# A change to a kernel

A Trainium2 kernel in raw Bass for eight cores. Each change is traced through the code before it is run; then its result is given, and at the end why.

## The inputs

From the reference program:

~~~python
kernel_name = 'mk_vit_tower_d2_tok_img768_r4_6b2b8d'
~~~

The reference program's inputs, by name, type and shape, before any split over the cores:

~~~text
x: float32 [8, 3, 128, 128]
L0_tok_W: float32 [192, 768]
L0_tok_b: float32 [192]
L0_attn_W_Q: float32 [12, 192, 64]
L0_attn_W_K: float32 [12, 192, 64]
L0_attn_W_V: float32 [12, 192, 64]
L0_attn_W_O: float32 [768, 192]
L0_ffn_w_fc_sh: float32 [192, 192]
L0_ffn_w_proj_sh: float32 [192, 192]
L0_ffn_w1: float32 [8, 192, 192]
L0_ffn_w2: float32 [8, 192, 192]
L0_ffn_router_w: float32 [8, 192]
L0_ffn_balance_bias: float32 [8]
L1_attn_in_proj_w: float32 [768, 192]
L1_attn_out_proj_w: float32 [192, 384]
L1_attn_conv1d_w: float32 [384, 1, 4]
L1_attn_conv1d_bias: float32 [384]
L1_attn_x_proj_w: float32 [44, 384]
L1_attn_dt_proj_w: float32 [384, 12]
L1_attn_dt_proj_bias: float32 [384]
L1_attn_A_log: float32 [384, 16]
L1_attn_D: float32 [384]
L1_attn_conv1d_w_b: float32 [384, 1, 4]
L1_attn_conv1d_bias_b: float32 [384]
L1_attn_x_proj_w_b: float32 [44, 384]
L1_attn_dt_proj_w_b: float32 [384, 12]
L1_attn_dt_proj_bias_b: float32 [384]
L1_attn_A_log_b: float32 [384, 16]
L1_attn_D_b: float32 [384]
L1_ffn_Wqkv: float32 [192, 576]
L1_ffn_Wproj: float32 [192, 192]
L1_ffn_Wrouter: float32 [192, 8]
L1_ffn_W1: float32 [8, 192, 768]
L1_ffn_W2: float32 [8, 768, 192]
L1_ffn_ln1_g: float32 [192]
L1_ffn_ln1_b: float32 [192]
L1_ffn_ln2_g: float32 [192]
L1_ffn_ln2_b: float32 [192]
~~~

## The kernel

This version passes the check below. Parts that the changes do not touch are left out, as marked.

~~~python
import concourse.bass as bass
from concourse import mybir
from contextlib import ExitStack
CORES, TOK, DIM = 8, 64, 192
PATCH_K = 768 // 128
HEADS = 12
PAIRS = HEADS // 2
GROUPS = HEADS // 4
LN_EPS = 1e-5
EXPERTS = 8
EPAIRS = EXPERTS // 2
INNER, STATE, RANK, TAPS = 384, 16, 12, 4
CT = INNER // 128
UNITS = 2 * CT
HCH = 6
MASKED = -1.0e30
EULER = 2.718281828459045
UP0 = (EPAIRS * DIM + DIM // 2) // 2
UP1 = 768 // 2
SOFTMAX_CHUNKS = ((0, 1), (1, 3))
SCORE_BANKS = (0, 6)
PROB_BANKS = (0, 1, 4)
Y_BANK = 5
X_BANK, Z_BANK, CONV_BANKS = 0, 5, (2, 3)
INPUT_BANKS, RAW_BANKS = (0, 2, 4), (1, 4)
SUM_AT = ((6, 0), (6, 1), (7, 0))
SUMMED = 4
RANK_BANKS = B_BANKS = (6, 7)
DTU_PARTS = ((0, 0, 1), (0, 1, CT), (1, 0, CT))
PACKS = {
# ... lines 31 to 39 left out
ALU = mybir.AluOpType
ACT = mybir.ActivationFunctionType
AX = mybir.AxisListType
HALF_STATES = STATE // 2
DECAY_BY_ACT = {0: 0, 1: 0, 2: HALF_STATES, 3: HALF_STATES, 4: HALF_STATES, 5: STATE}
EXPONENTS_BY_POOL = 1
BY_TENSOR = ((0, 1), (0, 2), (1, 1), (1, 2))
DIAG_EARLY, DIAGS = 4, len(BY_TENSOR) * TAPS
IN_HALVES = (0, 4, 5)
Z_STEPS = {"copied": 1, "silu": 2}
BY_VECTOR = ((0, 0), (1, 0))
STATES_KEPT = 5
XP = RANK + 2 * STATE
def build_tower(nc, io, out):
    ctx = ExitStack()
    with ctx:
        def sb(name, *shape, dt=F32):
            return ctx.enter_context(nc.sbuf_tensor(name, [128, *shape], dt))
        def sem(name):
            return ctx.enter_context(nc.semaphore(name))
        PS = ctx.enter_context(nc.psum_tensor("PS", [128, 8, 512], F32))
        W = {n: sb("w_" + n, *ap.shape[1:])[0:ap.shape[0]] for n, ap in io.items() if n not in ("m1_up", "m1_down", "m_dtw")}
# ... lines 62 to 65 left out
        loaded = {n: sem("loaded_" + n) for n in W}
# ... lines 67 to 80 left out
        ident, eye_stack = W["ident"], W["eye_stack"]
# ... lines 82 to 130 left out
        xc = sb("ssm_xc", 2, CT, TOK)
        dtr = sb("ssm_dt_rank_b_c", 2, TOK)
        bt = sb("ssm_bt", 2, HALF_STATES)
        c_scratch = nc.dram_tensor("ssm_c_scratch", (2, STATE, TOK), F32).ap()
        def lent(name, *places):
            n = len(W[name].shape) - 1
            names = "abcd"[:n]
            flat = W[name][:].rearrange(f"p {' '.join(names)} -> p ({' '.join(names)})")
            return [flat[:, k * STATE * TOK:(k + 1) * STATE * TOK].rearrange("p (n t) -> p n t", t=TOK) for k in places]
# ... lines 140 to 145 left out
        sp_a, sp_c, sp_w, sp_l = (by_channel(t[:].rearrange("p j k -> p (j k)")[:, k * channels:(k + 1) * channels])
                                  for t in (qk, qkT) for k in range(2))
# ... lines 148 to 152 left out
        sp_e = [by_token(PS[:, CONV_BANKS[0], 0:CT * TOK]), by_token(PS[:, RAW_BANKS[1], CT * TOK:2 * CT * TOK])]
        sp_raw = sp_p = [raw_pairs[:, :, 0], by_token(PS[:, RAW_BANKS[1], 0:CT * TOK])]
# ... lines 155 to 176 left out
        s_spread, s_twice = sem("ln_rstd_spread"), sem("ln_rstd_twice_copied")
# ... lines 178 to 211 left out
        m_dtrc, m_btc = sem("ssm_dt_rank_b_c_copied"), sem("ssm_bt_copied")
# ... lines 213 to 215 left out
        m_sabs, m_sexp = sem("ssm_softplus_abs"), sem("ssm_softplus_exp")
        m_sw, m_ln, m_rest = sem("ssm_softplus_one_plus"), sem("ssm_softplus_ln"), sem("ssm_softplus_rest")
# ... lines 218 to 223 left out
        m_in, m_scan = sem("ssm_inputs_formed"), sem("ssm_scanned")
        m_cp, m_cvx = sem("ssm_times_c_by_pool"), sem("ssm_times_c_by_dve")
# ... lines 226 to 236 left out
        half = lambda n: slice(64 * n, 64 * n + 64)
        columns = lambda n: slice(n * DIM // 2, (n + 1) * DIM // 2)
        @block.sync
        def _(sp):
# ... lines 241 to 249 left out
            def experts(p):
                sp.dma_start(up1[p][:], io["m1_up"][p]).then_inc(up1_loaded[p], 16)
                sp.dma_start(down1[p][:], io["m1_down"][p]).then_inc(down1_loaded[p], 16)
            experts(0)
            for d in range(2):
                sp.wait_ge(m_dtrc, d + 1)
                sp.dma_start(c_scratch[d], dtr[RANK + STATE:XP, d]).then_inc(m_cout[d], 16)
                sp.wait_ge(m_cout[d], 16)
                sp.dma_start(c_all[d].rearrange("p n t -> p (n t)"),
                             c_scratch[d].rearrange("n t -> (n t)").unsqueeze(0).to_broadcast([128, STATE * TOK])).then_inc(m_call[d], 16)
            for p in range(1, EPAIRS):
                experts(p)
# ... lines 262 to 264 left out
        LN_ORDER = (0, 1, 2, 4, 3, 5)
        xn_turn = {0: 0, 1: 1, 2: 2, 4: 3, 5: 4}
        UNSCALED = (0, 1, 2)
        def halves_of(u):
            return [slice(n, n + HALF_STATES) for n in range(0, STATE - DECAY_BY_ACT[u], HALF_STATES)]
        def scans_done(u, part=1):
            return sum(2 if v in IN_HALVES else 1 for v in range(u)) + (part + 1 if u in IN_HALVES else 1)
        def exponents_before(u):
            return sum(len(halves_of(v)) for v in range(u) if v != EXPONENTS_BY_POOL)
        def silu_done(engine, d):
            engine.wait_ge(m_silu, 2 * (d + 1))
        def along_rows(values, k, j0, j1):
            return values[:, k, j0:j1].unsqueeze(3).to_broadcast([128, j1 - j0, 2, 64])
        @block.gpsimd
        def _(pool):
# ... lines 280 to 284 left out
            pool.memset(dtw[:], 0.0).then_inc(s_zero, 1)
            pool.memset(dtr[:], 0.0).then_inc(s_zero, 1)
            pool.wait_ge(s_zero, 2)
            def ln_rstd(n):
                pool.wait_ge(s_var, LN_ORDER.index(n) + 1)
                pool.tensor_tensor(rstd[lo, n:n + 1], var_eps[lo, n:n + 1], neg_half[lo], ALU.pow).then_inc(s_rstd, 1)
            def first_probs(A, k, prob):
                j0, j1 = SOFTMAX_CHUNKS[0]
                pool.wait_ge(A.rec, 1)
                pool.tensor_tensor(prob[:, j0:j1], prob[:, j0:j1], along_rows(row_sum, k, j0, j1), ALU.mult).then_inc(A.prob_p, 1)
            ln_rstd(0)
            first_probs(A0, 0, prob0)
            ln_rstd(1)
            ln_rstd(2)
            def b_diagonal(d):
                pool.wait_ge(m_btc, d + 1)
                pool.tensor_tensor(b_diag[:, d], eye_stack[:].unsqueeze(1).to_broadcast([128, HALF_STATES, TOK]),
                                   bt[:, d].unsqueeze(2).to_broadcast([128, HALF_STATES, TOK]), ALU.mult).then_inc(m_bd, 1)
            def exponents():
                u = EXPONENTS_BY_POOL
                d, c = u // CT, u % CT
                pool.wait_ge(m_dt, d + 1)
                pool.wait_ge(m_ea, 1)
                for states in halves_of(u):
                    pool.tensor_tensor(decay[u][:, states, 1:],
                                       dts[:, d, c, 1:].unsqueeze(1).to_broadcast([128, HALF_STATES, TOK - 1]),
                                       exp_a[:, d, c, states].unsqueeze(2).to_broadcast([128, HALF_STATES, TOK - 1]),
                                       ALU.mult).then_inc(m_exps_p, 1)
            def times_c(u, part=None):
                pool.wait_ge(m_call[u // CT], 16)
                pool.wait_ge(m_scan, scans_done(u, 1 if part is None else part))
                states = slice(0, STATE) if part is None else slice(part * HALF_STATES, (part + 1) * HALF_STATES)
                to = state[u % STATES_KEPT][:, states]
                pool.tensor_tensor(to, to, c_all[u // CT][:, states], ALU.mult).then_inc(m_cp, 1)
            def skips(d):
                silu_done(pool, d)
                pool.wait_ge(loaded["m_d"], 16)
                to = yout[:, :, d] if d == 0 else yout[:, :, d, ::-1]
                pool.tensor_tensor(to, xc[:, d], W["m_d"][:, d].unsqueeze(2).to_broadcast([128, CT, TOK]), ALU.mult).then_inc(m_yo, 1)
            pool.wait_ge(loaded["eye_stack"], 16)
            silu_done(pool, 1)
            skips(0)
            skips(1)
            b_diagonal(0)
            pool.wait_ge(m_exps, 2)
            exponents()
            times_c(0, 0)
            times_c(0, 1)
            b_diagonal(1)
            for u in range(1, 4):
                times_c(u)
            times_c(4, 0)
            times_c(5, 0)
            ln_rstd(4)
            ln_rstd(3)
            first_probs(A1, 1, prob1)
            ln_rstd(5)
            pool.wait_ge(g_diff, 1)
            pool.wait_ge(s_zero, 3)
            pool.tensor_tensor(pair_w[:, 1:2], euler[:], pair_w[:, 0:1], ALU.pow).then_inc(g_e, 1)
            pool.wait_ge(g_e, 1)
            pool.wait_ge(s_x5, 2)
            pool.tensor_tensor(hx[lo], h[lo], x5[lo], ALU.add).then_inc(s_hx, 1)
        @block.scalar
        def _(act):
            def preload(function):
                act.activation(act_dummy[:, 1:2], act_dummy[:, 0:1], function)
            act.wait_ge(s_zero, 4)
            def copy(to, src):
                return act.activation(to, src, ACT.Copy)
            def scaled(to, src, n):
                return act.activation(to, src, ACT.Identity, scale=rstd_twice[:, n:n + 1])
            preload(ACT.Exp)
            act.wait_ge(A0.qk, 1)
            act.wait_ge(s_twice, 1)
            scaled(qk[:, 0:3].rearrange("p j k -> p (j k)"), PS[:, 0, 0:384], 0).then_inc(A0.qk_a, 1)
            act.wait_ge(A0.t, 1)
            copy(qkT[:, 0:3].rearrange("p j k -> p (j k)"), PS[:, 4, 0:384]).then_inc(A0.t_a, 1)
            def exps(A, prob, scale):
                for i, (j0, j1) in enumerate(SOFTMAX_CHUNKS):
                    act.wait_ge(A.sub, i + 1)
                    act.activation(prob[:, j0:j1], prob[:, j0:j1], ACT.Exp, scale=scale).then_inc(A.exp, 1)
            def probT_copies(A, probT):
                for j in (0, 2):
                    act.wait_ge(A.pt, j + 1)
                    copy(probT[:, j].rearrange("p a q -> p (a q)"), PS[:, PROB_BANKS[j], 0:128]).then_inc(A.pt_c, 1)
# ... lines 371 to 376 left out
            preload(ACT.Sigmoid)
            act.wait_ge(s_twice, 2)
            act.wait_ge(f_logit, 1)
            act.activation(score[:], PS[:, Y_BANK, 0:EXPERTS], ACT.Sigmoid, scale=rstd_twice[:, 1:2]).then_inc(f_score, 1)
# ... lines 381 to 385 left out
            def diagonals(first, last):
                act.wait_ge(loaded["m_conv"], 16)
                for i in range(first, last):
                    (d, c), k = BY_TENSOR[i // TAPS], i % TAPS
                    act.activation(diag[i], eye_stack[:], ACT.Identity, scale=W["m_conv"][:, d, c, k:k + 1]).then_inc(m_diag, 1)
            diagonals(0, DIAG_EARLY)
            act.wait_ge(f_t, 1)
# ... lines 393 to 396 left out
            diagonals(DIAG_EARLY, DIAGS)
            act.wait_ge(m_pad, 1)
            act.activation(conv[:, 1], xpad[:, 0, 66:2:-1], ACT.Identity, scale=W["m_conv"][:, 1, 0, 3:4],
                           bias=W["m_convb"][:, 1, 0:1]).then_inc(m_tap3, 1)
            act.wait_ge(m_taps, TAPS)
            act.activation(xc[:, 0, 0], conv[:, 0], ACT.Silu).then_inc(m_silu, 1)
            act.wait_ge(m_cv, 1)
            act.activation(xc[:, 0, 1:CT], conv_by_pe[0], ACT.Silu).then_inc(m_silu, 1)
            act.wait_ge(m_z, Z_STEPS["copied"])
            act.activation(zgate[:], zgate[:], ACT.Silu).then_inc(m_z, 1)
            act.wait_ge(m_taps, 2 * TAPS - 1)
            act.activation(xc[:, 1, 0], conv[:, 1], ACT.Silu).then_inc(m_silu, 1)
            act.wait_ge(m_cv, 2)
            act.activation(xc[:, 1, 1:CT], conv_by_pe[1], ACT.Silu).then_inc(m_silu, 1)
            act.preload_act_table_set("natural_log_exp_and_others")
            def softplus_abs(d):
                act.wait_ge(m_raw, d + 1)
                act.activation(sp_a[:, d], sp_raw[d], ACT.Abs).then_inc(m_sabs, 1)
            def softplus_exp(d):
                act.wait_ge(m_sabs, d + 1)
                act.activation(sp_e[d], sp_a[:, d], ACT.Exp, scale=-1.0).then_inc(m_sexp, 1)
            def softplus_ln(d):
                act.wait_ge(m_sw, d + 1)
                act.activation(sp_l[:, d], sp_w[:, d], ACT.Ln).then_inc(m_ln, 1)
            def dtu_copy(part):
                d, c0, c1 = DTU_PARTS[part]
                act.wait_ge(m_dut, part + 1)
                copy(duT[:, d, c0:c1].rearrange("p c x -> p (c x)"), PS[:, 7, c0 * 128:c1 * 128]).then_inc(m_dutc, 1)
            def decays(u, first=0, last=HALF_STATES):
                d, c = u // CT, u % CT
                if first == 0:
                    act.wait_ge((m_dt, m_dtc)[d], 1)
                    act.wait_ge(m_start, 4)
                    if u >= 3:
                        act.wait_ge(m_scan, scans_done(u - 3))
                skipped = STATE - DECAY_BY_ACT[u]
                for n in range(skipped + first, skipped + last):
                    i = act.activation(decay[u % 3][:, n, 1:], dts[:, d, c, 1:], ACT.Exp, scale=neg_a[:, d, c, n:n + 1])
                if skipped == 0 and last == STATE:
                    i.then_inc(m_dec, 1)
            def decays_from_exponents(u):
                for k, states in enumerate(halves_of(u)):
                    part = decay[u % 3][:, states, 1:]
                    if u == EXPONENTS_BY_POOL:
                        act.wait_ge(m_exps_p, k + 1)
                    else:
                        act.wait_ge(m_exps, exponents_before(u) + k + 1)
                    act.activation(part, part, ACT.Exp, scale=-1.0).then_inc(m_dec, 1)
            softplus_abs(0)
            softplus_exp(0)
            act.wait_ge(loaded["m_a"], 16)
            act.activation(exp_a[:], W["m_a"][:], ACT.Exp).then_inc(m_ea, 1)
            softplus_ln(0)
            softplus_abs(1)
            softplus_exp(1)
            act.wait_ge(m_bc, 2)
            copy(bt[:, 1], PS[:, B_BANKS[1], 0:HALF_STATES]).then_inc(m_btc, 1)
            act.wait_ge(m_ea, 1)
            act.activation(neg_a[:], exp_a[:], ACT.Copy, scale=-1.0).then_inc(m_start, 1)
            dtu_copy(0)
            decays_from_exponents(0)
            softplus_ln(1)
            dtu_copy(1)
            decays_from_exponents(1)
            act.wait_ge(m_du, 2)
            copy(dts[:, 1], dt_made[1]).then_inc(m_dtc, 1)
            decays(2, 0, 4)
            dtu_copy(2)
            decays(2, 4)
            decays_from_exponents(2)
            decays(3)
            decays_from_exponents(3)
            decays(4)
            decays_from_exponents(4)
            decays(5, 0, STATE)
            act.wait_ge(A1.qk, 1)
            copy(qk1[:].rearrange("p g k -> p (g k)")[:, 0:192], PS[:, 0, 0:192]).then_inc(A1.qk_a, 1)
# ... lines 474 to 480 left out
            def gelu(p):
                act.wait_ge(g_up, p + 1)
                if p >= 2:
                    act.wait_ge(g_t, p - 1)
                act.activation(hid1[p % 2].rearrange("p (b j) k -> p b (j k)", b=2),
                               PS[:, 2 * (p % 2):2 * (p % 2) + 2, 0:UP1], ACT.Gelu).then_inc(g_act, 1)
            def hiddenT_copy(p):
                act.wait_ge(g_t, p + 1)
                if p >= 2:
                    act.wait_ge(g_y, p - 1)
                copy(hidT1[p % 2][:, 4:6].rearrange("p j a t -> p (j a t)"), PS[:, 5, 0:256]).then_inc(g_ta, 1)
# ... lines 492 to 498 left out
        def _(dve):
            def ln_moments(n, src):
                dve.bn_stats(stats[lo, n, :], src).then_inc(s_stat, 1)
                dve.wait_ge(s_stat, n + 1 if n < 5 else n)
                dve.bn_aggr(moments[lo, n, :], stats[lo, n, :]).then_inc(s_mom, 1)
                dve.wait_ge(s_mom, n + 1 if n < 5 else n)
            def ln_variance(n, of, scale, eps):
                dve.tensor_scalar(var_eps[lo, n:n + 1], moments[lo, of, 1:2], scale, eps, ALU.mult, ALU.add).then_inc(s_var, 1)
            def xT_copy(n):
                k = xn_turn[n]
                dve.wait_ge(s_xt, k + 1)
                dve.tensor_copy(xT[:, n].rearrange("p a t -> p (a t)"), PS[:, 7, 0:128]).then_inc(s_xT, 1)
            def ln(n, src):
                k = xn_turn[n]
                ln_moments(n, src)
                ln_variance(n, n, 1.0, LN_EPS)
                dve.tensor_scalar(xm[lo, k % 2], src, moments[lo, n, 0:1], None, ALU.subtract).then_inc(s_xm, 1)
                if n in UNSCALED:
                    xT_copy(n)
                    dve.wait_ge(s_spread, n + 1)
                    to = rstd_twice[:, n:n + 1] if n < 2 else rstd_row[:]
                    dve.tensor_copy(to, PS[:, 4, 0:to.shape[1]]).then_inc(s_twice, 1)
                else:
                    dve.wait_ge(s_xm, k + 1)
                    dve.wait_ge(s_rstd, n + 1)
                    dve.tensor_scalar(xn[lo, k % 2], xm[lo, k % 2], rstd[lo, n:n + 1], None, ALU.mult).then_inc(s_xn, 1)
                    xT_copy(n)
            def ln_affine(n, of, src, gamma, beta):
                k = xn_turn[n]
                dve.wait_ge(loaded[gamma], 16)
                dve.scalar_tensor_tensor(xm[lo, k % 2], src, moments[lo, of, 0:1], W[gamma][lo], ALU.subtract,
                                         ALU.mult).then_inc(s_xm, 1)
                dve.wait_ge(s_xm, k + 1)
                dve.wait_ge(s_rstd, LN_ORDER.index(n) + 1)
                dve.scalar_tensor_tensor(xn[lo, k % 2], xm[lo, k % 2], rstd[lo, n:n + 1], W[beta][lo], ALU.mult, ALU.add).then_inc(s_xn, 1)
                xT_copy(n)
            dve.wait_ge(s_tok, 1)
            dve.wait_ge(loaded["tok_b"], 16)
            for c in range(2):
                dve.tensor_tensor(h[lo, columns(c)], W["tok_b"][lo, columns(c)], PS[half(c), 0, 0:DIM // 2], ALU.add).then_inc(s_h, 1)
            dve.wait_ge(s_h, 2)
            ln(0, h[lo])
            dve.wait_ge(A0.qk, 2)
            dve.wait_ge(s_twice, 1)
            dve.tensor_scalar(qk[:, 3:6].rearrange("p j k -> p (j k)"), PS[:, 1, 0:384], rstd_twice[:, 0:1], None,
                              ALU.mult).then_inc(A0.qk_v, 1)
            dve.wait_ge(A0.t, 2)
            dve.tensor_copy(qkT[:, 3:6].rearrange("p j k -> p (j k)"), PS[:, 5, 0:384]).then_inc(A0.t_v, 1)
            def softmax(A, k, prob):
                for i, (j0, j1) in enumerate(SOFTMAX_CHUNKS):
                    src = PS[:, SCORE_BANKS[i]:SCORE_BANKS[i] + 2, j0 * 64:j1 * 64].rearrange("p a (j k) -> p j a k", k=64)
                    dve.wait_ge(A.score, i + 1)
                    dve.tensor_reduce(row_max[:, k, j0:j1], src, AX.X, ALU.max).then_inc(A.max, 1)
                    dve.wait_ge(A.max, i + 1)
                    dve.tensor_tensor(prob[:, j0:j1], src, along_rows(row_max, k, j0, j1), ALU.subtract).then_inc(A.sub, 1)
                for i, (j0, j1) in enumerate(SOFTMAX_CHUNKS):
                    dve.wait_ge(A.exp, i + 1)
                    dve.tensor_reduce(row_sum[:, k, j0:j1], prob[:, j0:j1], AX.X, ALU.add).then_inc(A.sum, 1)
                    dve.wait_ge(A.sum, i + 1)
                    dve.reciprocal(row_sum[:, k, j0:j1], row_sum[:, k, j0:j1]).then_inc(A.rec, 1)
# ... lines 559 to 561 left out
            def probT_copy(A, probT):
                dve.wait_ge(A.pt, 2)
                dve.tensor_copy(probT[:, 1].rearrange("p a q -> p (a q)"), PS[:, PROB_BANKS[1], 0:128]).then_inc(A.pt_c, 1)
# ... lines 565 to 569 left out
            for c in range(2):
                dve.tensor_tensor(h[lo, columns(c)], h[lo, columns(c)], PS[half(c), 4, 0:DIM // 2], ALU.add).then_inc(s_h, 1)
            dve.wait_ge(s_h, 4)
            ln(1, h[lo])
            steps = [0]
            def routing_step(ins):
                steps[0] += 1
                ins.then_inc(f_rt, 1)
                dve.wait_ge(f_rt, steps[0])
# ... lines 579 to 589 left out
            dve.tensor_tensor(own[:], hot[:, 0].rearrange("p (e a) -> p e a", a=2),
                              W["parity"][:].unsqueeze(1).to_broadcast([128, EPAIRS, 2]), ALU.mult).then_inc(f_rt, 1)
            dve.tensor_reduce(total[:, 0:1], hot[:, 0], AX.X, ALU.add).then_inc(f_rt, 1)
            dve.wait_ge(f_rt, 8)
            dve.tensor_reduce(gate0[:], own[:], AX.X, ALU.add).then_inc(f_rt, 1)
            dve.wait_ge(f_rt, 9)
            dve.tensor_scalar(total[:, 0:1], total[:, 0:1], 1e-20, None, ALU.add).then_inc(f_rt, 1)
            dve.wait_ge(f_rt, 11)
            dve.reciprocal(total[:, 1:2], total[:, 0:1]).then_inc(f_rt, 1)
            dve.wait_ge(f_rt, 12)
            dve.tensor_scalar(gate0[:], gate0[:], total[:, 1:2], None, ALU.mult).then_inc(f_rt, 1)
            dve.wait_ge(f_up, 2)
            dve.tensor_scalar(relu0_at[1], PS[:, 1, 0:UP0], rstd_twice[:, 1:2], 0.0, ALU.mult, ALU.max).then_inc(f_relu_v, 1)
            dve.wait_ge(f_rt, 13)
            for q in range(EPAIRS // 2):
                dve.wait_ge(f_hid_a, q + 1)
                for at, size in ((0, 128), (256, 64)):
                    part = hid0[:, 384 * q + at:384 * q + at + 2 * size].rearrange("p (e x) -> p e x", e=2)
                    gates = gate0[:, 2 * q:2 * q + 2].unsqueeze(2).to_broadcast([128, 2, size])
                    dve.tensor_tensor(part, part, gates, ALU.mult).then_inc(f_hid_v, 1)
            dve.wait_ge(f_t, 2)
            dve.tensor_copy(hidT0[:, 3:6].rearrange("p j a t -> p (j a t)"), PS[:, 3, 0:384]).then_inc(f_tv, 1)
            dve.wait_ge(f_y, 1)
            dve.tensor_tensor(h[lo], h[lo], PS[lo, Y_BANK, 0:DIM], ALU.add).then_inc(f_lo, 1)
            dve.wait_ge(f_lo, 1)
            dve.tensor_tensor(h[lo], h[lo], PS[hi, Y_BANK, 0:DIM], ALU.add).then_inc(s_h, 1)
            dve.wait_ge(s_h, 5)
            ln(2, h[lo])
            for n in range(3):
                dve.memset(decay[n][:, :, 0:1], 0.0).then_inc(m_start, 1)
            dve.wait_ge(s_zero, 5)
            dve.wait_ge(s_twice, 3)
            dve.wait_ge(m_x, 1)
            dve.tensor_tensor(xpad[:, :, 3:67], x_pairs[:, :, 0], along_channels(rstd_row), ALU.mult).then_inc(m_pad, 1)
            dve.wait_ge(loaded["m_conv"], 16)
            def tap(j, k):
                d, c = BY_VECTOR[j]
                x = xpad[:, c, k:k + 64] if d == 0 else xpad[:, c, 69 - k:5 - k:-1]
                dve.scalar_tensor_tensor(conv[:, j], x, W["m_conv"][:, d, c, k:k + 1], conv[:, j], ALU.mult, ALU.add).then_inc(m_taps, 1)
            dve.wait_ge(m_pad, 1)
            dve.tensor_scalar(conv[:, 0], xpad[:, 0, 3:67], W["m_conv"][:, 0, 0, 3:4], W["m_convb"][:, 0, 0:1],
                              ALU.mult, ALU.add).then_inc(m_taps, 1)
            for k in range(TAPS - 1):
                dve.wait_ge(m_taps, 1 + k)
                tap(0, k)
            dve.wait_ge(m_x, 2)
            dve.tensor_tensor(zgate[:], z_pairs[:, :, 0], along_channels(rstd_row), ALU.mult).then_inc(m_z, 1)
            dve.wait_ge(m_tap3, 1)
            for k in range(TAPS - 1):
                dve.wait_ge(m_taps, TAPS + k)
                tap(1, k)
            def dt_rank_copy(d):
                dve.wait_ge(s_zero, 7)
                dve.wait_ge(m_dtr, d + 1)
                dve.tensor_copy(dtr[0:XP, d], PS[0:XP, RANK_BANKS[d], 0:64]).then_inc(m_dtrc, 1)
            def bt_copy(d):
                dve.wait_ge(m_bc, d + 1)
                dve.tensor_copy(bt[:, d], PS[:, B_BANKS[d], 0:HALF_STATES]).then_inc(m_btc, 1)
            def one_plus(d):
                dve.wait_ge(m_sexp, d + 1)
                dve.tensor_scalar(sp_w[:, d], sp_e[d], 1.0, None, ALU.add).then_inc(m_sw, 1)
            def rounding(d):
                dve.wait_ge(m_sw, d + 1)
                dve.scalar_tensor_tensor(sp_c[:, d], sp_w[:, d], 1.0, sp_e[d], ALU.subtract, ALU.subtract).then_inc(m_round, 1)
            def positive_part(d):
                dve.wait_ge(m_round, d + 1)
                dve.scalar_tensor_tensor(sp_p[d], sp_raw[d], 0.0, sp_c[:, d], ALU.max, ALU.subtract).then_inc(m_rest, 1)
            def dt(d):
                dve.wait_ge(m_rest, d + 1)
                dve.wait_ge(m_ln, d + 1)
                dve.tensor_tensor(dt_made[d], sp_l[:, d], sp_p[d], ALU.add).then_inc(m_dt, 1)
            def dtu(d):
                dve.wait_ge(m_dt, d + 1)
                dve.tensor_tensor(du[:, d], dt_made[d], xc[:, d], ALU.mult).then_inc(m_du, 1)
            def exponents(u):
                d, c = u // CT, u % CT
                dve.wait_ge(m_dt, 1)
                dve.wait_ge(m_ea, 1)
                if u >= 3:
                    dve.wait_ge(m_dtc, 1)
                    dve.wait_ge(m_scan, scans_done(u - 3))
                for states in halves_of(u):
                    dve.tensor_tensor(decay[u % 3][:, states, 1:],
                                      dts[:, d, c, 1:].unsqueeze(1).to_broadcast([128, HALF_STATES, TOK - 1]),
                                      exp_a[:, d, c, states].unsqueeze(2).to_broadcast([128, HALF_STATES, TOK - 1]),
                                      ALU.mult).then_inc(m_exps, 1)
            decays_made = lambda u: sum(max(len(halves_of(v)), 1) for v in range(u + 1))
            def scan(u, part=None):
                if part != 1:
                    dve.wait_ge(m_start, 3)
                    if u >= STATES_KEPT:
                        dve.wait_ge(m_y, u - STATES_KEPT + 1)
                    dve.wait_ge(m_in, u + 1)
                dve.wait_ge(m_dec, 1 if (u, part) == (0, 0) else decays_made(u))
                b, banks = (0, 2) if part is None else (part, 1)
                states = slice(b * HALF_STATES, (b + banks) * HALF_STATES)
                k = INPUT_BANKS[u % 3] + b
                dve.tensor_tensor_scan(state[u % STATES_KEPT][:, states].rearrange("p n t -> p (n t)"),
                                       decay[u % 3][:, states].rearrange("p n t -> p (n t)"),
                                       PS[:, k:k + banks, :].rearrange("p b x -> p (b x)"), 0.0,
                                       ALU.mult, ALU.add).then_inc(m_scan, 1)
            def times_c(u):
                dve.wait_ge(m_call[u // CT], 16)
                dve.wait_ge(m_scan, scans_done(u))
                to = state[u % STATES_KEPT][:, HALF_STATES:]
                dve.tensor_tensor(to, to, c_all[u // CT][:, HALF_STATES:], ALU.mult).then_inc(m_cvx, 1)
            dt_rank_copy(0)
            dt_rank_copy(1)
            bt_copy(0)
            one_plus(0)
            rounding(0)
            positive_part(0)
            dt(0)
            dtu(0)
            exponents(0)
            one_plus(1)
            rounding(1)
            positive_part(1)
            scan(0, 0)
            dt(1)
            dtu(1)
            scan(0, 1)
            exponents(2)
            scan(1)
            exponents(3)
            scan(2)
            exponents(4)
            scan(3)
            scan(4, 0)
            scan(4, 1)
            scan(5, 0)
            times_c(4)
            scan(5, 1)
            times_c(5)
            def fold_and_gate(k, c0, c1):
                bank = SUM_AT[c0][0]
                sums = PS[:, bank, 0:(c1 - c0) * SUMMED * TOK].rearrange("p (c a t) -> p c t a", a=SUMMED, t=TOK)
                dve.tensor_reduce(ymix[:, c0:c1], sums, AX.X, ALU.add).then_inc(m_mix, 1)
                dve.wait_ge(m_mix, k + 1)
                dve.tensor_tensor(ygate[:, c0:c1], ymix[:, c0:c1], zgate[:, c0:c1], ALU.mult).then_inc(m_g, 1)
# ... lines 730 to 735 left out
            for c in range(2):
                dve.tensor_tensor(h[lo, columns(c)], h[lo, columns(c)], PS[half(c), 4, 0:DIM // 2], ALU.add).then_inc(s_h, 1)
            dve.wait_ge(s_h, 7)
            ln_moments(3, h[lo])
            ln_variance(4, 3, 1.0 + LN_EPS, LN_EPS * LN_EPS)
            ln_variance(3, 3, 1.0, LN_EPS)
            ln_affine(4, 3, h[lo], "ln1_g", "ln1_b")
            dve.wait_ge(s_rstd, LN_ORDER.index(3) + 1)
            dve.tensor_scalar(x4[lo], h[lo], moments[lo, 3, 0:1], rstd[lo, 3:4], ALU.subtract, ALU.mult).then_inc(s_x4, 1)
            dve.wait_ge(A1.qk, 2)
# ... lines 746 to 754 left out
            for c in range(2):
                dve.tensor_tensor(x5[lo, columns(c)], x4[lo, columns(c)], PS[half(c), 4, 0:DIM // 2], ALU.add).then_inc(s_x5, 1)
            dve.wait_ge(s_x5, 2)
            ln_moments(5, x5[lo])
# ... lines 759 to 761 left out
            def routing1_step(ins):
                steps1[0] += 1
                ins.then_inc(g_rt, 1)
                dve.wait_ge(g_rt, steps1[0])
# ... lines 766 to 780 left out
            def hiddenT_copy(p):
                dve.wait_ge(g_t, p + 1)
                if p >= 2:
                    dve.wait_ge(g_y, p - 1)
                dve.tensor_copy(hidT1[p % 2][:, 0:4].rearrange("p j a t -> p (j a t)"), PS[:, 4, :]).then_inc(g_tv, 1)
            def gate_hidden(p):
                dve.wait_ge(g_act, p + 1)
                dve.tensor_scalar(hid1[p % 2], hid1[p % 2], gate1[:, p:p + 1], None, ALU.mult).then_inc(g_hid, 1)
            gate_hidden(0)
            gate_hidden(1)
# ... lines 791 to 795 left out
            dve.wait_ge(g_y, EPAIRS)
            dve.tensor_tensor(hx[lo], hx[lo], PS[lo, 6, 0:DIM], ALU.add).then_inc(s_final, 1)
            dve.wait_ge(s_final, 1)
            dve.tensor_tensor(final[lo], hx[lo], PS[hi, 6, 0:DIM], ALU.add).then_inc(s_final, 1)
        @block.tensor
        def _(pe):
            def keep_warm(products, bank=6, operand=ident):
                for _ in range(products):
                    pe.matmul(PS[:, bank, 256:384], operand, operand, start=True, stop=True)
            def warm_through(events, products=1, bank=6):
                for signal, value in events:
                    pe.wait_ge(signal, value)
                    keep_warm(products, bank)
            normed = lambda n: sum(m not in UNSCALED for m in xn_turn if xn_turn[m] <= xn_turn[n])
            def ln_transpose(n, *before):
# ... lines 811 to 841 left out
                pe.wait_ge(s_xT, k + 1)
            def project(n, bank, w, cols, done, tails_loaded=None):
                for b in range(2):
                    for c in range(2):
                        pe.matmul(PS[half(c), bank + b, 0:cols], xT[:, n, 0], w[:, c, b], start=True, stop=False)
                if tails_loaded is not None:
                    pe.wait_ge(tails_loaded, 16)
                for b in range(2):
                    for c in range(2):
                        mm = pe.matmul(PS[half(c), bank + b, 0:cols], xT[half(b), n, 1], w[half(b), c, 2], start=False, stop=True)
                    mm.then_inc(done, 1)
# ... lines 853 to 861 left out
            mm.then_inc(s_tok, 1)
            pe.wait_ge(loaded["ident"], 16)
            ln_transpose(0, (s_h, 1), (s_h, 2))
            pe.wait_ge(loaded["a0_qk"], 16)
            project(0, 0, W["a0_qk"], 384, A0.qk, qk_tails_loaded)
            def causal_mask(i):
                j0, j1 = SOFTMAX_CHUNKS[i]
                for a in range(2):
                    pe.matmul(PS[:, SCORE_BANKS[i] + a, j0 * 64:j1 * 64], W["eye_pair"][lo], W["causal"][lo, j0 * 64:j1 * 64],
                              start=True, stop=False, skip_group_check=True)
# ... lines 872 to 890 left out
            def transpose_probs(A, prob, *before):
                warm_through((*before, (A.sum, 1), (A.rec, 1)), bank=5)
                for (j0, j1), made in zip(SOFTMAX_CHUNKS, (A.prob_p, A.prob_v)):
                    pe.wait_ge(made, 1)
                    for j in range(j0, j1):
                        pe.transpose(PS[:, PROB_BANKS[j], 0:128], prob[:, j].rearrange("p a k -> p (a k)"), ident[:]).then_inc(A.pt, 1)
                keep_warm(1, bank=5)
            transpose_probs(A0, prob0)
# ... lines 899 to 913 left out
            mm.then_inc(A0.out, 1)
            def router(n, bank, col, w):
                for k, rows in enumerate((slice(0, 128), lo)):
                    for c in range(2):
                        mm = pe.matmul(PS[half(c), bank, col:col + EXPERTS], xT[rows, n, k], w[rows, k], start=(k == 0), stop=(k == 1))
                return mm
# ... lines 920 to 925 left out
            for q in range(EPAIRS // 2):
# ... lines 927 to 930 left out
                if q == 0:
                    mm.then_inc(f_t, 1)
                    keep_warm(1)
            pe.transpose(PS[0:96, 4, 0:128], hid0[:, 768:864], ident[:]).then_inc(f_t, 1)
            keep_warm(1)
            pe.wait_ge(loaded["m0_down"], 16)
# ... lines 937 to 947 left out
            mm.then_inc(f_y, 1)
            def channel_bias(to, bias):
                pe.matmul(to, ident[:], bias.unsqueeze(2).to_broadcast([128, bias.shape[1], TOK]),
                          start=True, stop=False, skip_group_check=True)
            pe.wait_ge(loaded["m_convb"], 16)
            pe.wait_ge(loaded["m_dtb"], 16)
            pe.wait_ge(f_hid_v, 2 * (EPAIRS // 2))
            channel_bias(sp_raw[0], W["m_dtb"][:, 0])
# ... lines 956 to 960 left out
            for c in range(CT):
                pe.matmul(x_pairs[:, c], W["m_in"][:, 0, c], twice(xT[:, 2, 0]), start=(c == 0), stop=False, skip_group_check=True)
            for c in range(CT):
                mm = pe.matmul(x_pairs[:, c, 0], W["m_in_tail"][lo, c], xT[lo, 2, 1], start=False, stop=True, skip_group_check=True)
                if c == CT - 1:
                    mm.then_inc(m_x, 1)
                pe.matmul(z_pairs[:, c, 0], W["m_in_tail"][hi, c], xT[hi, 2, 1], start=(c == 0), stop=False, skip_group_check=True)
            for c in range(CT):
                mm = pe.matmul(z_pairs[:, c], W["m_in"][:, 1, c], twice(xT[:, 2, 0]), start=False, stop=True, skip_group_check=True)
            mm.then_inc(m_x, 1)
            pe.wait_ge(m_pad, 1)
            for i, (d, c) in enumerate(BY_TENSOR):
                pe.wait_ge(m_diag, (i + 1) * TAPS)
                for k in range(TAPS):
                    x = xpad[:, c, k:k + TOK] if d == 0 else xpad[:, c, 69 - k:5 - k:-1]
                    for s in range(2):
                        mm = pe.matmul(conv_by_pe[d][half(s), c - 1], diag[i * TAPS + k][half(s)], x[half(s)], start=False,
                                       stop=(k == TAPS - 1), skip_group_check=True)
                if c == CT - 1:
                    mm.then_inc(m_cv, 1)
            pe.wait_ge(loaded["m_xp"], 16)
            pe.wait_ge(loaded["m_dtw"], 16)
            def dt_rank(d):
                silu_done(pe, d)
                for c in range(CT):
                    mm = pe.matmul(PS[0:XP, RANK_BANKS[d], 0:64], W["m_xp"][:, d, c, 0:XP], xc[:, d, c],
                                   start=(c == 0), stop=(c == CT - 1))
                mm.then_inc(m_dtr, 1)
            def b_columns(d):
                silu_done(pe, d)
                pe.wait_ge(m_dtrc, d + 1)
                for s in range(2):
                    for c in range(CT):
                        at = RANK + s * HALF_STATES
                        mm = pe.matmul(PS[half(s), B_BANKS[d], 0:HALF_STATES], xc[:, d, c], W["m_xp"][:, d, c, at:at + HALF_STATES],
                                       start=(c == 0), stop=(c == CT - 1))
                mm.then_inc(m_bc, 1)
            def dt_raw(d):
                pe.wait_ge(m_dtrc, d + 1)
                for c in range(CT):
                    to, of = (raw_pairs[:, c], twice(dtr[:, 0])) if d == 0 else (sp_raw[1][:, c], dtr[:, 1])
                    mm = pe.matmul(to, dtw[:, d, c * 128:c * 128 + 128], of, start=False, stop=True, skip_group_check=True)
                mm.then_inc(m_raw, 1)
            dt_rank(0)
            dt_raw(0)
            dt_rank(1)
            b_columns(0)
            pe.wait_ge(s_twice, 3)
            channel_bias(sp_raw[1], W["m_dtb"][:, 1])
            dt_raw(1)
            b_columns(1)
            def transpose_dtu(part):
                d, c0, c1 = DTU_PARTS[part]
                pe.wait_ge(m_du, d + 1)
                pe.wait_ge(m_btc, 2)
                if part > 0:
                    pe.wait_ge(m_dutc, part)
                for c in range(c0, c1):
                    for s in range(2):
                        mm = pe.matmul(PS[half(s), 7, c * 128:c * 128 + 128], du[:, d, c], ident[:], start=True, stop=True)
                mm.then_inc(m_dut, 1)
            def form_inputs(u):
                d, c = u // CT, u % CT
                pe.wait_ge(m_dutc, next(k for k, (pd, c0, c1) in enumerate(DTU_PARTS) if pd == d and c < c1) + 1)
                pe.wait_ge(m_bd, d + 1)
                if u == 0:
                    pe.wait_ge(m_dt, 1)
                elif u == 1:
                    pe.wait_ge(m_round, 1)
                    silu_done(pe, 1)
                elif u == 2:
                    pe.wait_ge(m_z, Z_STEPS["copied"])
                    pe.wait_ge(m_du, 2)
                    pe.wait_ge(m_dtc, 1)
                else:
                    pe.wait_ge(m_scan, scans_done(u - 3))
                k = INPUT_BANKS[u % 3]
                for s in range(2):
                    mm = pe.matmul(PS[:, k + s, :], duT[half(s), d, c], b_diag[half(s), d].rearrange("p n t -> p (n t)"),
                                   start=True, stop=True)
                mm.then_inc(m_in, 1)
            def in_order(values, d):
                return values if d == 0 else values[..., ::-1]
            def sum_at(c):
                bank, at = SUM_AT[c]
                return PS[:, bank, at * SUMMED * TOK:(at + 1) * SUMMED * TOK]
            def start_sums(c0, c1):
                pe.wait_ge(m_yo, 2)
                bank, size = SUM_AT[c0][0], (c1 - c0) * SUMMED * TOK
                to = PS[:, bank, 0:size].rearrange("p (c a t) -> p c a t", a=SUMMED, t=TOK)[:, :, 0:2]
                pe.matmul(to, ident[:], yout[:, c0:c1], start=True, stop=False, skip_group_check=True)
            def sum_states(u):
                d, c = u // CT, u % CT
                for n in range(0, STATE, SUMMED):
                    if n == 0:
                        pe.wait_ge(m_cp, 1 if u == 0 else u + 2)
                    elif n == HALF_STATES and u == 0:
                        pe.wait_ge(m_cp, 2)
                    elif n == HALF_STATES and u in IN_HALVES[1:]:
                        pe.wait_ge(m_cvx, IN_HALVES.index(u))
                    mm = pe.matmul(sum_at(c), ident[:], in_order(state[u % STATES_KEPT][:, n:n + SUMMED], d), start=False,
                                   stop=(n == STATE - SUMMED and d == 1), skip_group_check=True)
                mm.then_inc(m_y, 1)
            keep_warm(1, bank=0)
            transpose_dtu(0)
            form_inputs(0)
            transpose_dtu(1)
            start_sums(0, CT - 1)
            form_inputs(1)
            transpose_dtu(2)
            form_inputs(2)
            sum_states(0)
            form_inputs(3)
            sum_states(1)
            form_inputs(4)
            start_sums(CT - 1, CT)
            sum_states(2)
            form_inputs(5)
            for u in range(3, UNITS):
                sum_states(u)
            pe.wait_ge(loaded["m_out"], 16)
            for c in range(CT):
                pe.wait_ge(m_g, 2 if c == CT - 1 else 1)
                for k in range(2):
                    mm = pe.matmul(PS[half(k), 4, 0:DIM // 2], ygate[:, c], W["m_out"][:, c, columns(k)],
                                   start=(c == 0), stop=(c == CT - 1))
            mm.then_inc(m_o, 1)
            ln_transpose(4, (s_h, 6), (s_h, 7))
            pe.wait_ge(loaded["a1_qk"], 16)
            project(4, 0, W["a1_qk"], 192, A1.qk)
            pe.wait_ge(A1.qk_a, 1)
            pe.transpose(PS[:, 4, 0:128], qk1[:, 0], ident[:]).then_inc(A1.t, 1)
            keep_warm(1)
            pe.wait_ge(A1.qk_v, 1)
            for g in range(1, GROUPS):
                mm = pe.transpose(PS[:, 5, (g - 1) * 128:g * 128], qk1[:, g], ident[:])
            mm.then_inc(A1.t, 1)
            for copied, groups, bank in ((A1.t_v, (0,), SCORE_BANKS[0]), (A1.t_a, (1, 2), SCORE_BANKS[1])):
                pe.wait_ge(copied, 1)
                for pair in ((0, 3), (2, 1)):
                    for g in groups:
                        for hd in pair:
                            rows = slice(32 * hd, 32 * hd + 32)
                            mm = pe.matmul(PS[half(hd // 2), bank + hd % 2, g * 64:g * 64 + 64], qkT1[rows, g, 0:64],
                                           qkT1[rows, g, 64:128], start=True, stop=True, tile_position=(32 * hd, 64 * (hd // 2)))
                mm.then_inc(A1.score, 1)
            pe.wait_ge(loaded["a1_v"], 16)
            project(4, 2, W["a1_v"], 96, A1.v)
            transpose_probs(A1, prob1, (A1.max, 1), (A1.max, 2), (A1.sub, 1), (A1.sub, 2))
            pe.wait_ge(A1.v_c, 1)
            pe.wait_ge(A1.pt_c, 3)
# ... lines 1112 to 1140 left out
            def transpose_hidden(p):
                pe.wait_ge(g_hid, p + 1)
                if p >= 1:
                    pe.wait_ge(g_ta, p)
                    pe.wait_ge(g_tv, p)
                for j in range(HCH):
                    mm = pe.transpose(PS[:, 4 + j // 4, (j % 4) * 128:(j % 4) * 128 + 128], hid1[p % 2][:, j], ident[:])
                mm.then_inc(g_t, 1)
            def down(p):
                pe.wait_ge(down1_loaded[p], 16)
                pe.wait_ge(g_ta, p + 1)
                pe.wait_ge(g_tv, p + 1)
                for j in range(HCH):
                    for c in range(2):
                        mm = pe.matmul(PS[half(c), 6, 0:DIM], hidT1[p % 2][:, j, c], down1[p][:, c, j],
                                       start=(p == 0 and j == 0), stop=(p == EPAIRS - 1 and j == HCH - 1))
                mm.then_inc(g_y, 1)
# ... lines 1158 to 1176 left out
    def two_groups(w0, w1):
        one = []
        for w in (w0, w1):
            n = w.shape[1] // 2
            a, b = w[:, :n], w[:, n:]
            one.append(np.stack([a[:128], b[:128], np.concatenate([a[128:], b[128:]], 0)], 1))
        return f(np.stack(one, 1))
# ... lines 1184 to 1203 left out
    def group0(c):
        w, cols = i["L0_ffn_w1"], []
        for p in range(0, EPAIRS, 2):
            one, two = w[2 * p + c], w[2 * p + 2 + c]
            cols += [one[:, :128], two[:, :128], one[:, 128:], two[:, 128:]]
        return np.concatenate(cols + [i["L0_ffn_w_fc_sh"][:, 96 * c:96 * c + 96]], 1)
# ... lines 1210 to 1246 left out
def lay_out_image(x):
    import numpy as np
    p = x.reshape(3, 8, 16, 8, 16).transpose(0, 2, 4, 1, 3).reshape(PATCH_K // 2, 2, 128, TOK)
    return {"patches": np.ascontiguousarray(p.transpose(2, 0, 1, 3))}
def kernel(**inputs):
# ... lines 1252 to 1258 left out
    io = {n: nc.dram_tensor(f"in_{n}", a.shape, mybir.dt.from_np(a.dtype), kind="ExternalInput").ap()
          for n, a in {**weights, **images[0]}.items()}
    out = nc.dram_tensor("out", (TOK, DIM), F32, kind="ExternalOutput").ap()
# ... lines 1262 to 1267 left out
~~~

## The check

Each version is built for the chip and then run in the instruction-level simulator with its race detector on. The run must end, and the outputs must be finite and agree with the reference within bounds. A version can fail by a data race, a semaphore race, a deadlock, NaN or inf, wrong values, a read of memory that it has not written, or a refusal by the build. The simulator fills memory that was never written with NaN and refuses most reads of bytes that still belong to an earlier tile. The race detector takes semaphore waits and drains, with what follows from them, as order. Queue order serves between TensorE's matmuls and transposes, except in the row-tile case below; on another engine it does not order a compute instruction's write after an earlier compute instruction's read, whatever the distance. It also counts as data races, when nothing orders them, two engines on one PSUM bank and 32-partition quadrant, reads included; two matmuls from different row tiles of one tiling mode into one bank and quadrant; and two Pool instructions in which different Q7 cores both read or both write the same 16 partitions, the cores being counted from each operand's start partition. A wait on an engine's compute instruction covers its earlier compute instructions. Most reads of SBUF or PSUM bytes last written under another tensor's name are refused, padding included.

## Change 1, to the kernel above

~~~diff
--- before.py
+++ after.py
@@ -310,10 +310,10 @@
                                        dts[:, d, c, 1:].unsqueeze(1).to_broadcast([128, HALF_STATES, TOK - 1]),
                                        exp_a[:, d, c, states].unsqueeze(2).to_broadcast([128, HALF_STATES, TOK - 1]),
                                        ALU.mult).then_inc(m_exps_p, 1)
-            def times_c(u, part=None):
+            def times_c(u, part):
                 pool.wait_ge(m_call[u // CT], 16)
-                pool.wait_ge(m_scan, scans_done(u, 1 if part is None else part))
-                states = slice(0, STATE) if part is None else slice(part * HALF_STATES, (part + 1) * HALF_STATES)
+                pool.wait_ge(m_scan, scans_done(u, part))
+                states = slice(part * HALF_STATES, (part + 1) * HALF_STATES)
                 to = state[u % STATES_KEPT][:, states]
                 pool.tensor_tensor(to, to, c_all[u // CT][:, states], ALU.mult).then_inc(m_cp, 1)
             def skips(d):
@@ -332,7 +332,8 @@
             times_c(0, 1)
             b_diagonal(1)
             for u in range(1, 4):
-                times_c(u)
+                times_c(u, 0)
+                times_c(u, 1)
             times_c(4, 0)
             times_c(5, 0)
             ln_rstd(4)
@@ -415,6 +416,9 @@
             def softplus_exp(d):
                 act.wait_ge(m_sabs, d + 1)
                 act.activation(sp_e[d], sp_a[:, d], ACT.Exp, scale=-1.0).then_inc(m_sexp, 1)
+            def softplus_one_plus(d):
+                act.wait_ge(m_sexp, d + 1)
+                act.activation(sp_w[:, d], sp_e[d], ACT.Identity, bias=W["ones"][:, 0:1]).then_inc(m_sw, 1)
             def softplus_ln(d):
                 act.wait_ge(m_sw, d + 1)
                 act.activation(sp_l[:, d], sp_w[:, d], ACT.Ln).then_inc(m_ln, 1)
@@ -444,11 +448,15 @@
                     act.activation(part, part, ACT.Exp, scale=-1.0).then_inc(m_dec, 1)
             softplus_abs(0)
             softplus_exp(0)
+            act.wait_ge(loaded["ones"], 16)
+            softplus_one_plus(0)
             act.wait_ge(loaded["m_a"], 16)
             act.activation(exp_a[:], W["m_a"][:], ACT.Exp).then_inc(m_ea, 1)
             softplus_ln(0)
             softplus_abs(1)
             softplus_exp(1)
+            softplus_one_plus(1)
+            act.wait_ge(m_btc, 1)
             act.wait_ge(m_bc, 2)
             copy(bt[:, 1], PS[:, B_BANKS[1], 0:HALF_STATES]).then_inc(m_btc, 1)
             act.wait_ge(m_ea, 1)
@@ -645,9 +653,6 @@
             def bt_copy(d):
                 dve.wait_ge(m_bc, d + 1)
                 dve.tensor_copy(bt[:, d], PS[:, B_BANKS[d], 0:HALF_STATES]).then_inc(m_btc, 1)
-            def one_plus(d):
-                dve.wait_ge(m_sexp, d + 1)
-                dve.tensor_scalar(sp_w[:, d], sp_e[d], 1.0, None, ALU.add).then_inc(m_sw, 1)
             def rounding(d):
                 dve.wait_ge(m_sw, d + 1)
                 dve.scalar_tensor_tensor(sp_c[:, d], sp_w[:, d], 1.0, sp_e[d], ALU.subtract, ALU.subtract).then_inc(m_round, 1)
@@ -696,13 +701,11 @@
             dt_rank_copy(0)
             dt_rank_copy(1)
             bt_copy(0)
-            one_plus(0)
             rounding(0)
             positive_part(0)
             dt(0)
             dtu(0)
             exponents(0)
-            one_plus(1)
             rounding(1)
             positive_part(1)
             scan(0, 0)
@@ -987,13 +990,11 @@
                                    start=(c == 0), stop=(c == CT - 1))
                 mm.then_inc(m_dtr, 1)
             def b_columns(d):
-                silu_done(pe, d)
                 pe.wait_ge(m_dtrc, d + 1)
                 for s in range(2):
-                    for c in range(CT):
-                        at = RANK + s * HALF_STATES
-                        mm = pe.matmul(PS[half(s), B_BANKS[d], 0:HALF_STATES], xc[:, d, c], W["m_xp"][:, d, c, at:at + HALF_STATES],
-                                       start=(c == 0), stop=(c == CT - 1))
+                    at = RANK + s * HALF_STATES
+                    mm = pe.matmul(PS[half(s), B_BANKS[d], 0:HALF_STATES], dtr[0:XP, d], ident[0:XP, at:at + HALF_STATES],
+                                   start=True, stop=True)
                 mm.then_inc(m_bc, 1)
             def dt_raw(d):
                 pe.wait_ge(m_dtrc, d + 1)
@@ -1002,11 +1003,12 @@
                     mm = pe.matmul(to, dtw[:, d, c * 128:c * 128 + 128], of, start=False, stop=True, skip_group_check=True)
                 mm.then_inc(m_raw, 1)
             dt_rank(0)
+            pe.wait_ge(s_twice, 3)
+            channel_bias(sp_raw[1], W["m_dtb"][:, 1])
             dt_raw(0)
             dt_rank(1)
             b_columns(0)
-            pe.wait_ge(s_twice, 3)
-            channel_bias(sp_raw[1], W["m_dtb"][:, 1])
+            keep_warm(2, bank=0)
             dt_raw(1)
             b_columns(1)
             def transpose_dtu(part):
@@ -1053,15 +1055,15 @@
                 d, c = u // CT, u % CT
                 for n in range(0, STATE, SUMMED):
                     if n == 0:
-                        pe.wait_ge(m_cp, 1 if u == 0 else u + 2)
-                    elif n == HALF_STATES and u == 0:
-                        pe.wait_ge(m_cp, 2)
-                    elif n == HALF_STATES and u in IN_HALVES[1:]:
-                        pe.wait_ge(m_cvx, IN_HALVES.index(u))
+                        pe.wait_ge(m_cp, 2 * min(u, 4) + max(u - 4, 0) + 1)
+                    elif n == HALF_STATES and u < 4:
+                        pe.wait_ge(m_cp, 2 * u + 2)
+                    elif n == HALF_STATES:
+                        pe.wait_ge(m_cvx, u - 3)
                     mm = pe.matmul(sum_at(c), ident[:], in_order(state[u % STATES_KEPT][:, n:n + SUMMED], d), start=False,
                                    stop=(n == STATE - SUMMED and d == 1), skip_group_check=True)
                 mm.then_inc(m_y, 1)
-            keep_warm(1, bank=0)
+            keep_warm(3, bank=0)
             transpose_dtu(0)
             form_inputs(0)
             transpose_dtu(1)
@@ -1071,11 +1073,11 @@
             form_inputs(2)
             sum_states(0)
             form_inputs(3)
+            form_inputs(4)
             sum_states(1)
-            form_inputs(4)
             start_sums(CT - 1, CT)
+            form_inputs(5)
             sum_states(2)
-            form_inputs(5)
             for u in range(3, UNITS):
                 sum_states(u)
             pe.wait_ge(loaded["m_out"], 16)
~~~

### Trace

1. The diff, in order.
- Pool `times_c`: `part` is now required. Units 1 to 3 become two calls each, so `m_cp` gets more increments; `state` and `c_all` are touched by halves.
- ACT: new `softplus_one_plus`, which reads `sp_e[d]` (PSUM) and `W["ones"][:, 0:1]`, writes `sp_w` and increments `m_sw`. New waits on `loaded["ones"]` and `m_btc`.
- DVE: `one_plus` is removed, both definition and calls.
- PE `b_columns`: it now reads `dtr` and `ident` instead of `xc` and `m_xp`, one matmul per half. `silu_done` is dropped.
- PE: `channel_bias(sp_raw[1])` moves before `dt_raw(0)`. `keep_warm(2, bank=0)` is added, and a later `keep_warm` goes from 1 to 3.
- PE `sum_states`: new `m_cp` thresholds; the `m_cvx` ones are rewritten with the same values.
- PE: `form_inputs(4)` moves before `sum_states(1)`, and `form_inputs(5)` before `sum_states(2)`.

2. `m_cp` counts. Pool order is (0,0)=1, (0,1)=2, (1,0)=3, (1,1)=4, (2,·)=5,6, (3,·)=7,8, (4,0)=9, (5,0)=10. The wait at n=0 is `2 * min(u, 4) + max(u - 4, 0) + 1`, which gives 1, 3, 5, 7, 9, 10 for u=0..5. At n=8, u<4 waits `2 * u + 2` = 2, 4, 6, 8; u=4 and u=5 wait `m_cvx` 1 and 2, matching DVE `times_c(4)` then `times_c(5)`. Every threshold names exactly the right instruction.

3. Do the Pool halves wait for the scans? `scans_done(1, part)` = 2+1 = 3 for either part, because unit 1 is not in `IN_HALVES`. Units 2 and 3 give 4 and 5; (4,0) gives 5+1 = 6; (5,0) gives 7+1 = 8. The DVE scan order is 0a, 0b, 1, 2, 3, 4a, 4b, 5a, 5b, so the counts agree. The two halves touch disjoint columns of `state`. Slot 0 is rewritten by `scan(5, 0)` after `m_y` >= 1, and `sum_states(0)` has by then waited for both Pool halves.

4. Is the ACT chain ordered within itself? `softplus_exp` increments `m_sexp`; `softplus_one_plus` waits `m_sexp` d+1 and increments `m_sw`; `softplus_ln` waits `m_sw` d+1. Each read after write has its semaphore. The value is e·1 + 1 in fp32, as before. The Trainium skill's ScalarE page gives bias as a per-partition [128,1] pointer operand and allows PSUM reads, so the form is legal.

5. Who writes the bias bytes? `act.wait_ge(loaded["ones"], 16)` precedes the first use. The entry `ones` and its shape lie in `lay_out_weights`, which is left out in part. No printed line declares it or contradicts it; this remains an unseen point and carries no verdict.

6. Do PSUM banks collide around the moved one-plus? `sp_e[0]` is in bank 2. DVE `rounding(0)` reads it only after `m_sw` 1, which follows the ACT read. `form_inputs(1)` writes banks 2 and 3 after `m_round` 1, which follows `m_sw`. `sp_e[1]` is in bank 4: ACT reads it, then `rounding(1)` waits `m_sw` 2. `form_inputs(2)` writes bank 4 after `m_du` 2 and `m_dtc` 1; the latter is an ACT increment issued after `softplus_one_plus(1)` and so covers its read. DVE meanwhile touches banks 6, 7, 2 and 1. Nothing meets.

7. What did the removed DVE-to-ACT edge protect? Previously ACT's wait on `m_sw` 1 implied `bt_copy(0)` was done, so the increments of `m_btc` were ordered. Without it, could ACT's `bt[:, 1]` copy raise `m_btc` first and release `b_diagonal(0)` early? The new `act.wait_ge(m_btc, 1)` sits before that copy, and only DVE can give the first increment. `act.wait_ge(m_pad, 1)` already keeps the `m_start` increment behind the three DVE memsets. The old `m_sw` 2 edge covered DVE through `exponents(0)`; `decays_from_exponents(0)` waits `m_exps`, `dtu_copy` waits `m_dut` (PE after `m_du`), and the `dts[:, 1]` copy waits `m_du` 2. The regions `sp_w` and `sp_l` are separate 384-column halves of `qkT`, whose attention users ended long before. No uncovered access appears.

8. Is that new wait a cycle? `m_btc` 1 needs `bt_copy(0)`, hence `m_bc` 1 and `m_dtr` 2. PE reaches `dt_rank(1)` and `b_columns(0)` needing only `m_silu` 4, which ACT raised earlier, `s_twice` 3, and `m_dtrc` 1. None needs a later ACT instruction.

9. `b_columns` values. The stationary operand is `dtr[0:44, d]`, shape [44, 64]; the moving one is `ident[0:44, at:at+8]` with `at` = 12 or 20. The product is [64, 8] holding `dtr[at+n, t]`, rows 12–19 and 20–27, which are the B rows of `dt_rank`. `wait_ge(m_dtrc, d + 1)` orders the DVE write of `dtr` before the read, and also the DVE read of bank 6 or 7 before the overwrite. All 44 rows are written; `ident` was waited for earlier. Both matmuls start at partition 0, the same row tile, with outputs at partitions 0 and 64. Dropping `silu_done` is harmless since `xc` is no longer read there.

10. The moved bias. `wait_ge(s_twice, 3)` moves with it and orders DVE's `rstd_row` read of bank 4. The bias sets `start=True` in bank 4; `dt_raw(0)` works in bank 1, `dt_rank(1)` in bank 7, `b_columns(0)` in bank 6, so `dt_raw(1)` still adds onto the bias. The Trainium skill's PSUM page says the clear covers only that bank, so no group is disturbed.

11. The warm products write bank 0, columns 256–383. `x_pairs` was there; its DVE reader ended at `m_pad` 1, which PE already awaited. `form_inputs(0)` later overwrites with `start=True`.

12. The reordered `form_inputs`. Unit 4 waits `m_scan` >= 3, so scan 1 has left banks 2 and 3. Unit 5 waits 4, so scan 2 has left banks 4 and 5. Neither scan needs `sum_states(1)` or `(2)`: only `scan(5)` needs `m_y`, and just 1, given by `sum_states(0)`. `m_bd` 2 comes before Pool's `times_c(1, 0)`. `start_sums(2, 3)` writes bank 7 after `form_inputs(3)` waited `m_dutc` 3, so the last ACT read there is done. No cycle appears.

13. Weighing: no fault follows from the printed lines. The riskiest new access is ACT's `bt[:, 1]` increment of `m_btc`, closed by `act.wait_ge(m_btc, 1)`; the residual doubt is the unseen `ones` entry. The forecast is a pass.

Verdict before the run: it passes the check (chance of passing: 85 in 100).

### Result

The version passed the check. It also gave the right result on a Trainium2 chip.

## Why change 1 passed

A near version failed with a semaphore race:

~~~text
SemaphoreRace: Activation (I-252) increments semaphore 204:ssm_bt_copied from 1 to 2 and is not ordered after Pool (I-115)'s wait for it >= 1, which can be met by DVE (I-509) (incremented it to 1) and also by this update: on hardware the wait may pass after either.
~~~

From that version to this one:

~~~diff
--- before.py
+++ after.py
@@ -457,4 +457,5 @@
             softplus_exp(1)
             softplus_one_plus(1)
+            act.wait_ge(m_btc, 1)
             act.wait_ge(m_bc, 2)
             copy(bt[:, 1], PS[:, B_BANKS[1], 0:HALF_STATES]).then_inc(m_btc, 1)
~~~

The easiest place to break is `m_btc`, which two engines increment. DVE's `bt_copy(0)` should give 1 and ACT's `copy(bt[:, 1], ...)` 2, while Pool's `b_diagonal(0)` waits for >= 1 before it reads `bt[:, 0]`.

Before the change, `softplus_ln(0)` waited for `m_sw` 1. That came from DVE's `one_plus(0)`, which DVE issued after `bt_copy(0)`. The check's rule that a wait on an engine's compute instruction covers its earlier compute instructions therefore put ACT's later increment behind DVE's. Moving the one-plus to ACT made `m_sw` an ACT signal, and the edge was gone. `act.wait_ge(m_bc, 2)` does not replace it: it is PE's count, and PE reaches it without `bt_copy(0)`.

The near version lacks only `act.wait_ge(m_btc, 1)`. Its message names the ACT increment from 1 to 2, DVE's increment to 1, and a Pool wait for >= 1, the value `pool.wait_ge(m_btc, d + 1)` takes at d = 0. The deciding rule comes from the message: an increment that nothing orders must not be able to meet a wait that another increment can also meet. With the line in place, only DVE can supply the first count. A Pool read of an unwritten `bt[:, 0]` was not run.

The trace in hindsight. Step 7 decided it: it named the lost `m_sw` edge, the possible early release of `b_diagonal(0)`, and the wait that closes it.

Step 8 says PE gets there "needing only" `m_silu` 4, `s_twice` 3 and `m_dtrc` 1. PE also passes `pe.wait_ge(loaded["m_xp"], 16)` and `pe.wait_ge(loaded["m_dtw"], 16)` first; these are loads, so there is still no cycle.

Step 13 calls the `bt[:, 1]` increment the "riskiest new access". The copy and its increment stand in both versions; what changed is the order behind them.

Step 5 rested on left-out lines for `ones`; the passing run settles that it is loaded and has a usable shape and value. Bank 1 for `raw_pairs` in step 10 is likely, since its definition is left out.

To carry over. When work moves from one engine to another, list which semaphore increments the removed cross-engine wait also ordered, above all on a semaphore that two engines increment and a third waits on at a lower count.
